# A change to a kernel

A Trainium2 kernel in raw Bass. Each change is traced through the code before it is run; then its result is given, and at the end why.

## The inputs

From the reference program:

~~~python
kernel_name = 'mk_xattn_ffn_d1_seqx_r4_2a9f97'
~~~

The reference program's inputs, by name, type and shape:

~~~text
x: float32 [4, 512, 512]
ctx_512: float32 [4, 512, 128]
L0_xattn_Wq: float32 [128, 128]
L0_xattn_Wk: float32 [128, 128]
L0_xattn_gamma_raw: float32 []
L0_ffn_router_w: float32 [8, 512]
L0_ffn_gate_w: float32 [8, 512, 352]
L0_ffn_up_w: float32 [8, 512, 352]
L0_ffn_down_w: float32 [8, 352, 512]
L0_ffn_s_gate_w: float32 [512, 704]
L0_ffn_s_gate_b: float32 [704]
L0_ffn_s_up_w: float32 [512, 704]
L0_ffn_s_up_b: float32 [704]
L0_ffn_s_down_w: float32 [704, 512]
L0_ffn_s_down_b: float32 [512]
~~~

## The kernel

This version passes the check below. Parts that the changes do not touch are left out, as marked.

~~~python
from contextlib import ExitStack
import concourse.bass as bass
from concourse import mybir
F32 = mybir.dt.float32
F16 = mybir.dt.float16
I32 = mybir.dt.int32
U32 = mybir.dt.uint32
ALU = mybir.AluOpType
ACT = mybir.ActivationFunctionType
AX = mybir.AxisListType
P = 128
NB, S, D = 4, 512, 512
TB = S // P
NT = NB * TB
T = NB * S
C = 128
KD = D // P
E, TOPK = 8, 2
I = 352
SI = 704
HEADS = 4
EPS = 1e-5
KTH = int(S * 0.3)
WIN = 8
PROBES = 5
ACT_TILES = 2
START_Z, SPAN_Z = 0.507, 1.5
XS, WS, HS = 16.0, 64.0, 4.0
XW = XS * WS
HW = HS * WS
DOWN_ROWS = [0, 128, I - P]
DOWN_ZERO = [0, 0, 2 * P - (I - P)]
SH_ROWS = [0, 128, 256, 384, 512, SI - P]
SH_ZERO = [0, 0, 0, 0, 0, 5 * P - (SI - P)]
DC, SC = len(DOWN_ROWS), len(SH_ROWS)
GU = 2 * I
GU_HI, GU_LO = 0, KD * GU
DN_HI, DN_LO = 2 * KD * GU, 2 * KD * GU + DC * D
EW = DN_LO + DC * D
SH = (E - 2) * EW
SG_HI, SG_LO = SH, SH + KD * 2 * SI
SD_HI, SD_LO = SH + 2 * KD * 2 * SI, SH + 2 * KD * 2 * SI + SC * D
BLOCKS = T * TOPK // P + E - 1
HEAD_BLOCKS = 3
RING = 8
TABLE_AT = [(0, 10), (10, 21), (21, 2 * NT)]
DUMMY = T
def weight_units():
    units = []
    for c in range(KD):
        for n, w in enumerate(("s_gate", "s_up")):
            units.append(([(w, None, c * P, SI)], SG_HI + (2 * c + n) * SI, SG_LO + (2 * c + n) * SI, SI, 0))
    for q in range(SC):
        units.append(([("s_down", None, SH_ROWS[q], D)], SD_HI + q * D, SD_LO + q * D, D, SH_ZERO[q]))
    for e in range(E):
        b = e * EW
        for c in range(KD):
            units.append(([("gate", e, c * P, I), ("up", e, c * P, I)], b + GU_HI + c * GU, b + GU_LO + c * GU, GU, 0))
        for q in range(DC):
            units.append(([("down", e, DOWN_ROWS[q], D)], b + DN_HI + q * D, b + DN_LO + q * D, D, DOWN_ZERO[q]))
    return units
UNITS = weight_units()
EARLY = 2 * KD
PER_EXPERT = KD + DC
LATE = EARLY + SC + (E - 2) * PER_EXPERT
LAST = LATE + PER_EXPERT
UNITS_AT = [SC + 10, 12, 10, 10]
assert EARLY + sum(UNITS_AT) == LATE
BY_POOL = LAST - EARLY
def stage_counts():
    at, early, out = [0, 0], [0] * 4, []
    for n, (src, *_) in enumerate(UNITS):
        if n < EARLY:
            early[n % 4] += 16 * len(src)
            out.append(early[n % 4])
        else:
            at[n % 2] += 16 * len(src)
            out.append(at[n % 2])
    return out
STAGED = stage_counts()
def build(nc, x, ctx_in, wq, wk, gamma, router, gate, up, down, s_gate, s_gate_b, s_up, s_up_b, s_down, s_down_b,
          out, xn_dram):
    es = ExitStack()
    def sb(name, shape, dt=F32):
        return es.enter_context(nc.sbuf_tensor(name, shape, dt))
    def sem(name):
        return es.enter_context(nc.semaphore(name))
    dram = {"gate": gate, "up": up, "down": down, "s_gate": s_gate, "s_up": s_up, "s_down": s_down}
    W = sb("W", [P, E * EW], F16)
    sim = sb("sim", [P, TB, S])
# ... lines 91 to 93 left out
    xb = sb("xb", [P, TB, D])
    xn = sb("xn", [P, 2, 2 * D], F16)
    ysh = sb("ysh", [P, 2, D])
# ... lines 97 to 99 left out
    stage = sb("stage", [P, 2, SI])
    below = sb("below", [P, S])
    sdb = sb("sdb", [P, 2, D], F16)
    ident = sb("ident", [P, P])
# ... lines 104 to 110 left out
    gam = sb("gam", [P, 4])
# ... lines 112 to 136 left out
    early = hS[:, :, :, :].rearrange("p s c t -> p (s c t)").bitcast(F32)[:, 0:4 * SI].rearrange("p (a n) -> p a n", a=4)
# ... lines 138 to 143 left out
    def rv(at, n):
        return rt[:, at:at + n]
# ... lines 146 to 181 left out
    bank = [es.enter_context(nc.psum_tensor(f"bank{i}", [P, 512], F32)) for i in range(8)]
# ... lines 183 to 191 left out
    d_stage = [sem(f"d_stage{i}") for i in range(2)]
# ... lines 193 to 201 left out
    s_rw = sem("s_rw")
    s_gam = sem("s_gam")
    s_cT = sem("s_cT")
    s_cTc = sem("s_cTc")
# ... lines 206 to 210 left out
    s_x1 = sem("s_x1")
# ... lines 212 to 217 left out
    s_xT = sem("s_xT")
    s_lg = sem("s_lg")
    s_lgc = sem("s_lgc")
# ... lines 221 to 224 left out
    s_hlo = sem("s_hlo")
    s_yps = sem("s_yps")
    s_y = sem("s_y")
    s_whi = sem("s_whi")
    s_wlo = sem("s_wlo")
    s_wloD = sem("s_wloD")
    s_cnt = sem("s_cnt")
# ... lines 232 to 255 left out
    N_CONST = 12
    @block.sync
    def _(sp):
        sp.dma_start(below[:, 0:C], wq).then_inc(d_w, 16)
        sp.dma_start(below[:, C:2 * C], wk).then_inc(d_w, 16)
        sp.dma_start(kT[:, :].rearrange("p (t c) -> p t c", t=TB), ctx_in[0].rearrange("(t p) c -> p t c", p=P)).then_inc(d_ctx, 16)
        def load_early(n):
            if n >= 4:
                sp.wait_ge(s_wloD, n - 3)
            (name, e, row, cols), = UNITS[n][0]
            sp.dma_start(early[:, n % 4, 0:cols], dram[name][row:row + P, :]).then_inc(d_early[n % 4], 16)
        for n in range(4):
            load_early(n)
        sp.dma_start(gam[:, 0:1], gamma.to_broadcast([P, 1])).then_inc(d_in, 16)
        sp.dma_start(ysh[0:E, 0, :], router).then_inc(d_in, 16)
        sp.dma_start(ysh[0:1, 1, :], s_down_b).then_inc(d_in, 16)
        for n, v in enumerate((s_gate_b, s_up_b)):
            for q in range(SC):
                sp.dma_start(bias[:, n, q:q + 1], v[SH_ROWS[q]:SH_ROWS[q] + P, :]).then_inc(d_in, 16)
        sp.dma_start(xb[:, :, :], x[0].rearrange("(t p) d -> p t d", p=P)).then_inc(d_x, 16)
        for n in range(4, EARLY):
            load_early(n)
        sp.wait_ge(s_zero, 1)
        sp.dma_start(xn_dram[DUMMY:DUMMY + P, :], xn[:, 0, :]).then_inc(d_zero, 16)
        sp.dma_start(out[DUMMY:DUMMY + P, :], ylast[:, 0, :]).then_inc(d_zero, 16)
        for b in range(NB):
            if b + 1 < NB:
                sp.wait_ge(s_sim, TB * (b + 1))
                sp.dma_start(kT[:, :].rearrange("p (t c) -> p t c", t=TB), ctx_in[b + 1].rearrange("(t p) c -> p t c", p=P)).then_inc(d_ctx, 16)
            for t in range(TB):
                g = TB * b + t
                sp.wait_ge(s_x1, g + 1)
                sp.dma_start(out[g * P:(g + 1) * P, :], xb[:, t, :]).then_inc(d_x1, 16)
            for t in range(TB):
                g = TB * b + t
                sp.wait_ge(s_nlo, g + 1)
                sp.dma_start(xn_dram[g * P:(g + 1) * P, :], xn[:, t % 2, :]).then_inc(d_xn[t % 2], 16)
            if b + 1 < NB:
                sp.dma_start(xb[:, :, :], x[b + 1].rearrange("(t p) d -> p t d", p=P)).then_inc(d_x, 16)
        sp.wait_ge(d_x1, 16 * NT)
        for i in range(2):
            sp.wait_ge(d_xn[i], 16 * NT // 2)
        sp.wait_ge(d_zero, 32)
    @block.gpsimd
    def _(pool):
        chain = [0]
        def link(ins):
            chain[0] += 1
            ins.then_inc(s_pool, 1)
            pool.wait_ge(s_pool, chain[0])
# ... lines 306 to 308 left out
        pool.wait_ge(s_const, 1)
        pool.tensor_copy(ident16[:, :], ident[:, :]).then_inc(s_const, 1)
        link(pool.memset(row0[:, :], 0.0))
        pool.memset(row0[0:1, :], 1.0).then_inc(s_const, 1)
# ... lines 313 to 315 left out
        units = iter(range(EARLY, LAST))
        def split_lo(n):
            src, hi, lo, cols, zero = UNITS[n]
            st = stage[:, n % 2, 0:cols]
            pool.wait_ge(s_whi, n + 1)
            link(pool.tensor_scalar(st, st, WS, 1.0, ALU.mult, ALU.mult))
            last = pool.tensor_tensor(W[:, lo:lo + cols], st, W[:, hi:hi + cols], ALU.subtract)
            if zero:
                link(last)
                link(pool.memset(W[0:zero, hi:hi + cols], 0.0))
                last = pool.memset(W[0:zero, lo:lo + cols], 0.0)
            last.then_inc(s_wlo, 1)
        def split_some(k):
            for _ in range(k):
                split_lo(next(units))
        def power(n):
            pool.wait_ge(s_var, n + 1)
            pool.tensor_tensor(rstd[:, :], pw[:, 0, :], pw[:, 1, :], ALU.pow).then_inc(s_rstd, 1)
        def add_shared(b, t, src):
            g = TB * b + t
            pool.wait_ge(s_y, g + 1)
            pool.wait_ge(d_x1, 16 * TB * (b + 1))
            pool.dma_start(out[g * P:(g + 1) * P, :], src[:, t % 2, :], accum_op=ALU.add).then_inc(d_y[t % 2], 16)
        def xn_lo(b, t):
            g = TB * b + t
            pool.wait_ge(s_nhi, g + 1)
            pool.tensor_tensor(xn[:, t % 2, D:2 * D], xb[:, t, :], xn[:, t % 2, 0:D], ALU.subtract).then_inc(s_nlo, 1)
        for b in range(NB):
            power(3 * b)
            power(3 * b + 1)
            split_some(UNITS_AT[b])
            pool.wait_ge(s_bad, b + 1)
            pool.partition_all_reduce(bad[:, 1:2], bad[:, 0:1], P, bass.bass_isa.ReduceOp.max).then_inc(s_badr, 1)
            if b:
                add_shared(b - 1, 0, ysh)
                add_shared(b - 1, 1, ysh)
            power(3 * b + 2)
            if b:
                add_shared(b - 1, 2, ysh)
            xn_lo(b, 0)
            xn_lo(b, 1)
            if b:
                add_shared(b - 1, 3, ysh)
            xn_lo(b, 2)
            xn_lo(b, 3)
        pool.wait_ge(s_A, NT)
        pool.iota(iota, [[1, P]], base=0, channel_multiplier=0, allow_small_or_imprecise_dtypes=True).then_inc(s_const, 1)
        pool.iota(io8, [[1, E]], base=0, channel_multiplier=0, allow_small_or_imprecise_dtypes=True).then_inc(s_const, 1)
        pool.iota(tok1, [[P, NT]], base=1, channel_multiplier=1, allow_small_or_imprecise_dtypes=True).then_inc(s_const, 1)
# ... lines 365 to 376 left out
        def gather(j, p):
            link2(pool.tensor_copy(gidx[:, p:p + 1], idx[:, bass.ds(j, 1)]), s_gi, j + 1)
            pool.indirect_dma_start(out=xg[p], out_offset=None, in_=xn_dram,
                                    in_offset=bass.IndirectOffsetOnAxis(ap=gidx[:, p:p + 1], axis=0)).then_inc(d_xg[p], 16)
        def scatter(j, m, p):
            if isinstance(j, int) and j == 0:
                for i in range(2):
                    pool.wait_ge(d_y[i], 16 * NT // 2)
            pool.wait_ge(s_y2, j + 1)
            if not (isinstance(j, int) and j == 0):
                pool.wait_ge(d_sc[1 - p], 16 * (m + 1) if p else 16 * m)
            link2(pool.tensor_copy(sidx[:, p:p + 1], idx[:, bass.ds(j, 1)]), s_si, j + 1)
            pool.indirect_dma_start(out=out, out_offset=bass.IndirectOffsetOnAxis(ap=sidx[:, p:p + 1], axis=0),
                                    in_=y2[:, p, :], in_offset=None, compute_op=ALU.add).then_inc(d_sc[p], 16)
        def link2(ins, s, v):
            ins.then_inc(s, 1)
            pool.wait_ge(s, v)
            pool.sem_inc(s_held, 1)
# ... lines 395 to 400 left out
        def step(j, m, p, fetch=True):
            if fetch:
                pool.wait_ge(s_x2ps, j + 1)
                gather(j + 2, p)
            if not (isinstance(j, int) and j == 0):
                scatter(j - 1, m if p else m - 1, 1 - p)
# ... lines 407 to 410 left out
    @block.scalar
    def _(act):
        loads = iter(range(EARLY, len(UNITS)))
        def load_unit(n):
            if n >= len(UNITS):
                return
            if n - 2 >= LAST:
                act.wait_ge(s_wloD, EARLY + n - 2 - LAST + 1)
            elif n - 2 >= EARLY:
                act.wait_ge(s_wlo, n - 2 - EARLY + 1)
            at = 0
            for name, e, row, cols in UNITS[n][0]:
                src = dram[name] if e is None else dram[name][e]
                act.dma_start(stage[:, n % 2, at:at + cols], src[row:row + P, :]).then_inc(d_stage[n % 2], 16)
                at += cols
        def split_hi(n):
            src, hi, lo, cols, zero = UNITS[n]
            if n == LATE:
                act.wait_ge(s_gu, NB * SC)
            if n == LAST:
                act.wait_ge(s_yps, NT)
            act.wait_ge(d_stage[n % 2], STAGED[n])
            act.activation(W[:, hi:hi + cols], stage[:, n % 2, 0:cols], ACT.Copy, scale=WS).then_inc(s_whi, 1)
            load_unit(n + 1)
        def split_some(k):
            for _ in range(k):
                split_hi(next(loads))
        load_unit(EARLY)
        act.wait_ge(s_wT, 1)
        act.activation(wqT[:, :], bank[0][:, 0:C], ACT.Copy).then_inc(s_wTc, 1)
        act.activation(wkT[:, :], bank[0][:, C:2 * C], ACT.Copy).then_inc(s_wTc, 1)
        def early_hi(n):
            src, hi, lo, cols, zero = UNITS[n]
            act.wait_ge(d_early[n % 4], STAGED[n])
            act.activation(W[:, hi:hi + cols], early[:, n % 4, 0:cols], ACT.Copy, scale=WS).then_inc(s_whi, 1)
        def small_inputs():
            act.wait_ge(s_wT, 2)
            act.activation(rwT[:, 0, :, :], bank[2][:, 0:KD * E].rearrange("p (c e) -> p c e", c=KD), ACT.Copy, scale=WS).then_inc(s_wTc, 1)
            act.wait_ge(d_in, 16 * (3 + 2 * SC))
            act.wait_ge(s_zero, 2)
            act.activation(sdb[0:1, 0, :], ysh[0:1, 1, :], ACT.Copy, scale=HW).then_inc(s_wTc, 1)
            act.activation(gam[:, 1:2], gam[:, 0:1], ACT.Sigmoid).then_inc(s_gam, 1)
        def proj(b):
            act.wait_ge(s_cT, 2 * b + 1)
            act.activation(qT[:, :], bank[0][:, :], ACT.Copy).then_inc(s_cTc, 1)
            act.wait_ge(s_cT, 2 * b + 2)
            act.activation(qT[:, :], bank[0][:, :], ACT.Copy).then_inc(s_cTc, 1)
            act.activation(kT[:, :], bank[1][:, :], ACT.Copy).then_inc(s_cTc, 1)
        def scores(b, t):
            g = TB * b + t
            act.wait_ge(s_sim, g + 1)
            if b:
                act.wait_ge(s_AT, TB * b)
                act.wait_ge(s_x1, TB * (b - 1) + t + 1)
            act.activation(sim[:, t, :], bank[t % 2][:, :], ACT.Copy).then_inc(s_simc, 1)
        def sig_scores(b, t):
            g = TB * b + t
            act.wait_ge(s_simc, g + 1)
            if g >= 2:
                act.wait_ge(s_A, g - 1)
            act.activation(sigA[:, t % 2, :], sim[:, t, :], ACT.Sigmoid, scale=1.0 / ((C / HEADS) ** 0.5 * HEADS)).then_inc(s_sigA, 1)
        def sh_sig(b, q):
            n = SC * b + q
            act.wait_ge(s_gu, n + 1)
            if n >= 2:
                act.wait_ge(s_hlo, n - 1)
            act.activation(sgt[:, q % 2, :], bank[4 + 2 * (q % 2)][:, :], ACT.Silu, bias=bias[:, 0, q:q + 1],
                           scale=1.0 / XW).then_inc(s_sg, 1)
        def sh_hi(b, q):
            n = SC * b + q
            act.wait_ge(s_t2, n + 1)
            if b and q == 0:
                act.wait_ge(s_yps, TB * b)
            act.activation(hS[:, 0, q, :], sgt[:, q % 2, :], ACT.Copy, scale=HS / XW).then_inc(s_hhi, 1)
        def xn_hi(b, t):
            g = TB * b + t
            act.wait_ge(s_xn, g + 1)
            if g >= 2:
                act.wait_ge(d_xn[t % 2], 16 * (g // 2))
                act.wait_ge(s_xnT, g - 1)
            else:
                act.wait_ge(d_zero, 32)
            act.activation(xn[:, t % 2, 0:D], xb[:, t, :], ACT.Copy).then_inc(s_nhi, 1)
        def x_T(b, t):
            g = TB * b + t
            act.wait_ge(s_xnT, g + 1)
            if b and t == 0:
                act.wait_ge(s_gu, SC * b)
            act.activation(xT[:, :, :, t * P:(t + 1) * P].rearrange("p s c t -> p (s c) t"),
                           bank[2 + t % 2][:, :].bitcast(F16).rearrange("p (c t) -> p c t", c=2 * KD), ACT.Copy).then_inc(s_xT, 1)
        def count(b, it):
            act.wait_ge(s_probe, PROBES * b + it + 1)
            for t in range(TB - ACT_TILES, TB):
                act.activation(signs[:, t - (TB - ACT_TILES), :], sim[:, t, :], ACT.Sign, bias=nprobe[:, t:t + 1],
                               accum_out=probe[:, 1, t:t + 1]).then_inc(s_cnt, 1)
        def shared_out(b, t, dst):
            g = TB * b + t
            act.wait_ge(s_yps, g + 1)
            if dst is ysh and g >= 2 or t >= 2:
                act.wait_ge(d_y[t % 2], 16 * (g // 2))
            act.activation(dst[:, t % 2, :], bank[4 + t][:, :], ACT.Copy, scale=1.0 / HW).then_inc(s_y, 1)
        proj(0)
        for t in range(TB):
            scores(0, t)
        small_inputs()
        for n in range(EARLY):
            early_hi(n)
        for b in range(NB):
            sig_scores(b, 0)
            sig_scores(b, 1)
            k = UNITS_AT[b]
            for it in range(PROBES):
                count(b, it)
                if b:
                    sh_sig(b - 1, it)
                    if it:
                        sh_hi(b - 1, it - 1)
                split_some(k // PROBES + (it < k % PROBES))
            if b:
                sh_sig(b - 1, SC - 1)
                sh_hi(b - 1, SC - 2)
                sh_hi(b - 1, SC - 1)
            if b + 1 < NB:
                proj(b + 1)
            sig_scores(b, 2)
            sig_scores(b, 3)
            if b:
                shared_out(b - 1, 0, ysh)
                shared_out(b - 1, 1, ysh)
            if b + 1 < NB:
                for t in range(TB):
                    scores(b + 1, t)
            if b:
                shared_out(b - 1, 2, ysh)
            xn_hi(b, 0)
            xn_hi(b, 1)
            x_T(b, 0)
            x_T(b, 1)
            if b:
                shared_out(b - 1, 3, ysh)
            xn_hi(b, 2)
            xn_hi(b, 3)
            x_T(b, 2)
            x_T(b, 3)
        sh_sig(NB - 1, 0)
        for q in range(SC):
            if q + 1 < SC:
                sh_sig(NB - 1, q + 1)
            if q == 0:
                act.wait_ge(s_top2, 1)
                act.activation(wt[:, 0, :], wt[:, 1, :], ACT.Sigmoid, scale=1.0 / XW).then_inc(s_wt, 1)
                act.wait_ge(s_wt, 1)
                act.activation(wt[:, 1, :], wt[:, 1, :], ACT.Sigmoid, scale=-1.0 / XW).then_inc(s_wt, 1)
            sh_hi(NB - 1, q)
        split_some(PER_EXPERT)
# ... lines 566 to 571 left out
        def routed_sig(j, p):
            act.wait_ge(s_gu2, j + 1)
            act.activation(sg2[:, p, :], bank[4 + 2 * p][:, 0:I], ACT.Silu, scale=1.0 / XW).then_inc(s_sig2, 1)
        def routed_h(j, p):
            act.wait_ge(s_h2ps, j + 1)
            if not (isinstance(j, int) and j < 2):
                act.wait_ge(s_y2ps, j - 1)
            act.activation(hT2[:, 0, :, p, :], bank[1][:, 0:DC * P].rearrange("p (c t) -> p c t", c=DC), ACT.Copy).then_inc(s_h2hi, 1)
        def routed_y(j, m, p):
            act.wait_ge(s_y2ps, j + 1)
            if not (isinstance(j, int) and j < 2):
                act.wait_ge(d_sc[p], 16 * m)
            act.activation(y2[:, p, :], bank[2 + p][:, :], ACT.Copy, scale=wcol[:, bass.ds(j, 1)]).then_inc(s_y2, 1)
        def step(j, m, p, fetch=True):
            first_block = isinstance(j, int) and j == 0
            if not first_block:
                routed_h(j - 1, 1 - p)
            routed_sig(j, p)
            if not first_block:
                routed_y(j - 1, m if p else m - 1, 1 - p)
# ... lines 592 to 597 left out
    def _(pe):
        pe.wait_ge(s_const, 1)
        pe.wait_ge(d_w, 32)
        pe.transpose(bank[0][:, 0:C], below[:, 0:C], ident[:, :])
        pe.transpose(bank[0][:, C:2 * C], below[:, C:2 * C], ident[:, :]).then_inc(s_wT, 1)
        def transpose_router():
            pe.wait_ge(d_in, 16 * (3 + 2 * SC))
            for c in range(KD):
                last = pe.transpose(bank[2][:, c * E:(c + 1) * E], ysh[0:E, 0, c * P:(c + 1) * P], ident[0:E, 0:E])
            last.then_inc(s_wT, 1)
        def proj(b):
            pe.wait_ge(d_ctx, 16 * (b + 1))
            if b == 0:
                pe.wait_ge(s_wTc, 2)
            else:
                pe.wait_ge(s_simc, TB * b)
                pe.wait_ge(s_lgc, b - 1) if b > 1 else None
            for t in range(TB):
                last = pe.transpose(bank[0][:, t * P:(t + 1) * P], kT[:, t * C:(t + 1) * C], ident[:, :])
            last.then_inc(s_cT, 1)
            pe.wait_ge(s_cTc, 3 * b + 1)
            pe.matmul(bank[0][:, :], wqT[:, :], qT[:, :], start=True, stop=True)
            pe.matmul(bank[1][:, :], wkT[:, :], qT[:, :], start=True, stop=True).then_inc(s_cT, 1)
        def scores(b, t):
            g = TB * b + t
            if t < 2:
                pe.wait_ge(s_cTc, 3 * b + 3)
            else:
                pe.wait_ge(s_simc, g - 1)
            pe.matmul(bank[t % 2][:, :], qT[:, t * P:(t + 1) * P], kT[:, :], start=True, stop=True).then_inc(s_sim, 1)
        def transpose_A(b, t):
            g = TB * b + t
            if t == 0:
                pe.wait_ge(s_A, TB * (b + 1))
            if b and t < 2:
                pe.wait_ge(s_xT, TB * b)
            elif t == 0:
                pe.wait_ge(s_rw, 1)
            if t >= 2:
                pe.wait_ge(s_x1, g - 1)
            for m in range(TB):
                last = pe.transpose(bank[2 + t % 2][:, m * P:(m + 1) * P], sim[:, m, t * P:(t + 1) * P], ident[:, :])
            last.then_inc(s_AT, 1)
        def transpose_xn(b, t):
            g = TB * b + t
            pe.wait_ge(s_nlo, g + 1)
            if t >= 2:
                pe.wait_ge(s_xT, g - 1)
            o = bank[2 + t % 2][:, :].bitcast(F16)
            for c in range(2 * KD):
                last = pe.transpose(o[:, c * P:(c + 1) * P], xn[:, t % 2, c * P:(c + 1) * P], ident16[:, :])
            last.then_inc(s_xnT, 1)
        def logits(b):
            pe.wait_ge(s_xT, TB * (b + 1))
            pe.wait_ge(s_simc, min(TB * (b + 2), NT))
            for t in range(TB):
                o = bank[0][:, t * E:(t + 1) * E]
                for c in range(KD):
                    xh, xl = (xT[:, s, c, t * P:(t + 1) * P] for s in range(2))
                    pe.matmul(o, xh, rwT[:, 0, c, :], start=(c == 0), stop=False)
                    pe.matmul(o, xh, rwT[:, 1, c, :], start=False, stop=False)
                    last = pe.matmul(o, xl, rwT[:, 0, c, :], start=False, stop=(c == KD - 1))
            last.then_inc(s_lg, 1)
        def shared_up(b, q):
            n = SC * b + q
            if n == 0:
                pe.wait_ge(s_wloD, EARLY)
            if q == 0:
                pe.wait_ge(s_xT, TB * (b + 1))
            if q >= 2:
                pe.wait_ge(s_t2, n - 1)
            elif b:
                pe.wait_ge(s_y, TB * b - 2 + 2 * q)
            for w in range(2):
                o = bank[4 + 2 * (q % 2) + w][:, :]
                for c in range(KD):
                    at = (2 * c + w) * SI + SH_ROWS[q]
                    wh, wl = W[:, SG_HI + at:SG_HI + at + P], W[:, SG_LO + at:SG_LO + at + P]
                    pe.matmul(o, wh, xT[:, 0, c, :], start=(c == 0), stop=False)
                    pe.matmul(o, wh, xT[:, 1, c, :], start=False, stop=False)
                    last = pe.matmul(o, wl, xT[:, 0, c, :], start=False, stop=(c == KD - 1))
            last.then_inc(s_gu, 1)
        def shared_down(b, t):
            if b == 0 and t == 0:
                pe.wait_ge(s_wlo, SC)
            pe.wait_ge(s_hlo, SC * (b + 1))
            o = bank[4 + t][:, :]
            pe.matmul(o, row0[:, :], sdb[:, 0, :], start=True, stop=False)
            pe.matmul(o, row0[:, :], sdb[:, 1, :], start=False, stop=False)
            for q in range(SC):
                hh, hl = (hS[:, s, q, t * P:(t + 1) * P] for s in range(2))
                wh, wl = W[:, SD_HI + q * D:SD_HI + (q + 1) * D], W[:, SD_LO + q * D:SD_LO + (q + 1) * D]
                pe.matmul(o, hh, wh, start=False, stop=False)
                pe.matmul(o, hh, wl, start=False, stop=False)
                last = pe.matmul(o, hl, wh, start=False, stop=(q == SC - 1))
            last.then_inc(s_yps, 1)
# ... lines 694 to 705 left out
        def table(n0, n1):
            for n in range(n0, n1):
                pe.wait_ge(s_oneh, n + 1)
                if n == 0:
                    pe.wait_ge(s_lgc, NB)
                pe.matmul(bank[0][:, 0:2 * BLOCKS], oneh[:, n % RING, :],
                          valh[:, n % RING, :, :].rearrange("p k b -> p (k b)"),
                          start=(n == 0), stop=(n == 2 * NT - 1)).then_inc(s_tabp, 1)
        proj(0)
        for t in range(TB):
            scores(0, t)
        transpose_router()
        for b in range(NB):
            if b:
                for q in range(SC):
                    shared_up(b - 1, q)
            if b + 1 < NB:
                proj(b + 1)
            transpose_A(b, 0)
            transpose_A(b, 1)
            if b:
                shared_down(b - 1, 0)
            transpose_A(b, 2)
            transpose_A(b, 3)
            if b:
                shared_down(b - 1, 1)
            if b + 1 < NB:
# ... lines 733 to 751 left out
        def routed_x(j, m, p):
            pe.wait_ge(d_xg[p], 16 * (m + 1))
            if isinstance(j, int) and j == 0:
                pe.wait_ge(s_route, 1)
            else:
                pe.wait_ge(s_x2, j)
            o = bank[0][:, :].bitcast(F16)
            for c in range(2 * KD):
                last = pe.transpose(o[:, c * P:(c + 1) * P], xg[p][:, c * P:(c + 1) * P], ident16[:, :])
            last.then_inc(s_x2ps, 1)
# ... lines 762 to 779 left out
        def routed_hT(j, p):
            pe.wait_ge(s_h2, j + 1)
            if not (isinstance(j, int) and j == 0):
                pe.wait_ge(s_h2lo, j)
            for c in range(DC):
                last = pe.transpose(bank[1][:, c * P:(c + 1) * P], h2[:, p, DOWN_ROWS[c]:DOWN_ROWS[c] + P], ident[:, :])
            last.then_inc(s_h2ps, 1)
# ... lines 787 to 798 left out
        def where(j):
            return pe.value_load(wbase[0:1, bass.ds(j, 1)], min_val=0, max_val=(E - 1) * EW)
        def step(j, m, p, fetch=True):
# ... lines 802 to 806 left out
            if first_block:
                pe.wait_ge(s_wlo, BY_POOL)
                pe.wait_ge(s_wloD, EARLY + PER_EXPERT)
            routed_up(j, p, where(j))
            if not first_block:
# ... lines 812 to 818 left out
    def _(dve):
        chain = [0]
        def link(ins):
            chain[0] += 1
            ins.then_inc(s_chain, 1)
            dve.wait_ge(s_chain, chain[0])
        dve.memset(xn[:, 0, :], 0.0).then_inc(s_zero, 1)
        dve.memset(sdb[:, :, :], 0.0).then_inc(s_zero, 1)
        def weight_lo(n, st):
            src, hi, lo, cols, zero = UNITS[n]
            dve.wait_ge(s_whi, n + 1)
            last = dve.scalar_tensor_tensor(W[:, lo:lo + cols], st, WS, W[:, hi:hi + cols], ALU.mult, ALU.subtract)
            if zero:
                link(last)
                link(dve.memset(W[0:zero, hi:hi + cols], 0.0))
                last = dve.memset(W[0:zero, lo:lo + cols], 0.0)
            last.then_inc(s_wloD, 1)
        dve.wait_ge(d_in, 16 * (3 + 2 * SC))
        dve.wait_ge(s_wTc, 4)
        dve.scalar_tensor_tensor(rwT[:, 1, :, :], bank[2][:, 0:KD * E].rearrange("p (c e) -> p c e", c=KD), WS,
                                 rwT[:, 0, :, :], ALU.mult, ALU.subtract)
        dve.scalar_tensor_tensor(sdb[0:1, 1, :], ysh[0:1, 1, :], HW, sdb[0:1, 0, :], ALU.mult, ALU.subtract).then_inc(s_rw, 1)
        dve.tensor_scalar(biasS[:, :, :], bias[:, :, :], XW, None, ALU.mult)
        dve.wait_ge(s_gam, 1)
        dve.wait_ge(s_const, 5)
        dve.tensor_scalar(gam[:, 2:3], gam[:, 1:2], -1.0, 1.0, ALU.mult, ALU.add)
        link(dve.tensor_scalar(gam[:, 3:4], gam[:, 1:2], 0.5, None, ALU.mult))
        for n in range(EARLY):
            weight_lo(n, early[:, n % 4, 0:UNITS[n][3]])
        def variance(src, n, eps):
            for t in range(TB):
                last = dve.bn_stats(stats[:, t, :], src[:, t, :])
            link(last)
            for t in range(TB):
                last = dve.bn_aggr(mv[:, t, :], stats[:, t, :])
            link(last)
            dve.tensor_scalar(pw[:, 0, :], mv[:, :, 1], eps, None, ALU.add).then_inc(s_var, 1)
            dve.wait_ge(s_rstd, n + 1)
        def threshold_start(b):
            dve.wait_ge(s_simc, TB * (b + 1))
            variance(sim, 3 * b, 1e-30)
            link(dve.tensor_tensor(dif[:, 0, :], mv[:, :, 1], rstd[:, :], ALU.mult))
            dve.scalar_tensor_tensor(probe[:, 0, :], dif[:, 0, :], START_Z, mv[:, :, 0], ALU.mult, ALU.add)
            dve.scalar_tensor_tensor(lo_[:, 0, :], dif[:, 0, :], -SPAN_Z, mv[:, :, 0], ALU.mult, ALU.add)
            dve.scalar_tensor_tensor(hi_[:, 0, :], dif[:, 0, :], SPAN_Z, mv[:, :, 0], ALU.mult, ALU.add)
            dve.memset(lo_[:, 1, :], float(S))
            link(dve.memset(hi_[:, 1, :], 0.0))
            dve.tensor_scalar(nprobe[:, :], probe[:, 0, :], -1.0, None, ALU.mult).then_inc(s_probe, 1)
        def threshold_probe(b, it):
            for t in range(TB - ACT_TILES):
                last = dve.tensor_scalar(above[:, t, :], sim[:, t, :], probe[:, 0, t:t + 1], None, ALU.is_ge, ALU.add,
                                         accum_out=probe[:, 1, t:t + 1])
            link(last)
            dve.wait_ge(s_cnt, ACT_TILES * (PROBES * b + it + 1))
            acts = probe[:, 1, TB - ACT_TILES:TB]
            link(dve.tensor_scalar(acts, acts, 0.5, S / 2, ALU.mult, ALU.add))
            dve.tensor_scalar(msk[:, 0, :], probe[:, 1, :], KTH - WIN / 2, None, ALU.is_ge)
            link(dve.tensor_scalar(msk[:, 1, :], probe[:, 1, :], KTH - WIN / 2, None, ALU.is_lt))
            for k, end in enumerate((lo_, hi_)):
                for w in range(2):
                    last = dve.copy_predicated(end[:, w, :], msk[:, k, :].bitcast(U32), probe[:, w, :])
            link(last)
            if it < PROBES - 1:
                link(dve.tensor_tensor(dif[:, :, :], lo_[:, :, :], hi_[:, :, :], ALU.subtract))
                link(dve.reciprocal(dif[:, 1, :], dif[:, 1, :]))
                link(dve.tensor_tensor(dif[:, 0, :], dif[:, 0, :], dif[:, 1, :], ALU.mult))
                link(dve.scalar_tensor_tensor(dif[:, 0, :], lo_[:, 1, :], KTH - WIN / 2 - 0.5, dif[:, 0, :], ALU.subtract, ALU.mult))
                dve.tensor_tensor(nprobe[:, :], dif[:, 0, :], lo_[:, 0, :], ALU.subtract)
                dve.tensor_tensor(probe[:, 0, :], lo_[:, 0, :], dif[:, 0, :], ALU.subtract).then_inc(s_probe, 1)
                dve.wait_ge(s_probe, PROBES * b + it + 2)
# ... lines 889 to 903 left out
        def threshold_below(t):
            if t < TB - ACT_TILES:
                link(dve.tensor_scalar(below[:, :], sim[:, t, :], hi_[:, 0, t:t + 1], -3e38, ALU.is_ge, ALU.mult))
                link(dve.tensor_tensor(below[:, :], below[:, :], sim[:, t, :], ALU.add))
            else:
                link(dve.tensor_scalar(below[:, :], sim[:, t, :], hi_[:, 0, t:t + 1], None, ALU.is_ge, ALU.add,
                                       accum_out=hi_[:, 1, t:t + 1]))
                link(dve.scalar_tensor_tensor(below[:, :], below[:, :], -3e38, sim[:, t, :], ALU.mult, ALU.add))
            link(dve.max(top[:, t, :], below[:, :]))
# ... lines 913 to 935 left out
        def layer_norm_x(b):
            dve.wait_ge(d_x, 16 * (b + 1))
            variance(xb, 3 * b + 1, EPS)
            link(dve.tensor_scalar(aff[:, 0, :], rstd[:, :], gam[:, 2:3], None, ALU.mult))
            link(dve.scalar_tensor_tensor(aff[:, 1, :], mv[:, :, 0], -1.0, aff[:, 0, :], ALU.mult, ALU.mult))
            link(dve.tensor_scalar(aff[:, 0, :], aff[:, 0, :], 1.0, None, ALU.add))
            for t in range(TB):
                last = dve.tensor_scalar(xb[:, t, :], xb[:, t, :], aff[:, 0, t:t + 1], aff[:, 1, t:t + 1], ALU.mult, ALU.add)
            link(last)
        def mask(b):
            for t in range(TB):
                g = TB * b + t
                dve.wait_ge(s_sigA, g + 1)
                dve.scalar_tensor_tensor(sim[:, t, :], sim[:, t, :], thr[:, t:t + 1], sigA[:, t % 2, :], ALU.is_ge,
                                         ALU.mult).then_inc(s_A, 1)
        def residual(b):
            dve.wait_ge(s_A, TB * (b + 1))
            for t in range(TB):
                g = TB * b + t
                link(dve.scalar_tensor_tensor(xb[:, t, :], sim[:, t, :], gam[:, 3:4], xb[:, t, :], ALU.mult, ALU.add))
                dve.wait_ge(s_AT, g + 1)
                dve.scalar_tensor_tensor(xb[:, t, :], bank[2 + t % 2][:, :], gam[:, 3:4], xb[:, t, :], ALU.mult,
                                         ALU.add).then_inc(s_x1, 1)
            dve.wait_ge(s_x1, TB * (b + 1))
        def normalise(b):
            variance(xb, 3 * b + 2, EPS)
            link(dve.tensor_scalar(rstd[:, :], rstd[:, :], XS, None, ALU.mult))
            link(dve.scalar_tensor_tensor(aff[:, 1, :], mv[:, :, 0], -1.0, rstd[:, :], ALU.mult, ALU.mult))
            dve.wait_ge(d_x1, 16 * TB * (b + 1))
            for t in range(TB):
                dve.tensor_scalar(xb[:, t, :], xb[:, t, :], rstd[:, t:t + 1], aff[:, 1, t:t + 1], ALU.mult,
                                  ALU.add).then_inc(s_xn, 1)
        def largest_logits(b):
            dve.wait_ge(s_lg, b + 1)
            tiles = slice(TB * b, TB * (b + 1))
            dve.tensor_copy(lg[:, tiles, :], bank[0][:, 0:TB * E].rearrange("p (t e) -> p t e", t=TB)).then_inc(s_lgc, 1)
            dve.wait_ge(s_lgc, b + 1)
            for g in range(TB * b, TB * (b + 1)):
                last = dve.max(mx[:, g, :], lg[:, g, :])
            link(last)
            for g in range(TB * b, TB * (b + 1)):
                last = dve.max_index(mxi[:, g, :], mx[:, g, :], lg[:, g, :])
            link(last)
        def shared_lo(b, q):
            n = SC * b + q
            dve.wait_ge(s_hhi, n + 1)
            dve.scalar_tensor_tensor(hS[:, 1, q, :], sgt[:, q % 2, :], HS / XW, hS[:, 0, q, :], ALU.mult,
                                     ALU.subtract).then_inc(s_hlo, 1)
        def shared_hidden(b, q):
            n = SC * b + q
            if q:
                shared_lo(b, q - 1)
            dve.wait_ge(s_sg, n + 1)
            dve.scalar_tensor_tensor(sgt[:, q % 2, :], bank[5 + 2 * (q % 2)][:, :], biasS[:, 1, q:q + 1], sgt[:, q % 2, :],
                                     ALU.add, ALU.mult).then_inc(s_t2, 1)
            if q == SC - 1:
                shared_lo(b, q)
        for b in range(NB):
            threshold_start(b)
            if b:
                largest_logits(b - 1)
            for it in range(PROBES):
                threshold_probe(b, it)
                if b:
                    shared_hidden(b - 1, it)
                if it == 0:
                    layer_norm_x(b)
# ... lines 1003 to 1063 left out
        def routed_x(j, p):
            dve.wait_ge(s_x2ps, j + 1)
            if not (isinstance(j, int) and j < 2):
                dve.wait_ge(s_gu2, j - 1)
            dve.tensor_copy(xT2[:, p, :, :, :].rearrange("p s c t -> p (s c t)").bitcast(F32), bank[0][:, :]).then_inc(s_x2, 1)
        def routed_hidden(j, p):
            dve.wait_ge(s_sig2, j + 1)
            if not (isinstance(j, int) and j < 2):
                dve.wait_ge(s_h2ps, j - 1)
            dve.scalar_tensor_tensor(h2[:, p, :], bank[5 + 2 * p][:, 0:I], HS / XW, sg2[:, p, :], ALU.mult,
                                     ALU.mult).then_inc(s_h2, 1)
        def routed_h(j, p):
            dve.wait_ge(s_h2hi, j + 1)
            dve.tensor_tensor(hT2[:, 1, :, p, :], bank[1][:, 0:DC * P].rearrange("p (c t) -> p c t", c=DC),
                              hT2[:, 0, :, p, :], ALU.subtract).then_inc(s_h2lo, 1)
        def step(j, m, p, fetch=True):
            first_block = isinstance(j, int) and j == 0
            if not first_block:
                routed_h(j - 1, 1 - p)
            if first_block or not (isinstance(j, int) and j == BLOCKS - 1):
                routed_x(j + 1, 1 - p)
            routed_hidden(j, p)
# ... lines 1086 to 1092 left out
def run_blocks(eng, step):
    for j in range(HEAD_BLOCKS):
        step(j, j // 2, j % 2)
    with eng.Fori(0, (BLOCKS - HEAD_BLOCKS - 2) // 2) as i:
        step(2 * i + HEAD_BLOCKS, i + HEAD_BLOCKS // 2, 1)
        step(2 * i + (HEAD_BLOCKS + 1), i + (HEAD_BLOCKS // 2 + 1), 0)
    for j in (BLOCKS - 2, BLOCKS - 1):
        step(j, j // 2, j % 2, fetch=False)
def kernel(**inputs):
# ... lines 1102 to 1112 left out
    for name, shape in shapes.items():
        arrays[name + "_in"] = np.ascontiguousarray(inputs[name]).reshape(shape)
        args.append(nc.dram_tensor(name + "_in", shape, F32, kind="ExternalInput").ap())
    out = nc.dram_tensor("out_dram", (T + P, D), F32, kind="ExternalOutput").ap()
    xn_dram = nc.dram_tensor("xn_dram", (T + P, 2 * D), mybir.dt.float16, kind="Internal").ap()
# ... lines 1118 to 1121 left out
~~~

## The check

Each version is built for the chip and then run in the instruction-level simulator with its race detector on. The run must end, and the outputs must be finite and agree with the reference within bounds. A version can fail by a data race, a semaphore race, a deadlock, NaN or inf, wrong values, a read of memory that it has not written, or a refusal by the build. The simulator fills memory that was never written with NaN and refuses most reads of bytes that still belong to an earlier tile. The race detector takes semaphore waits and drains, with what follows from them, as order. Queue order serves between TensorE's matmuls and transposes, except in the row-tile case below; on another engine it does not order a compute instruction's write after an earlier compute instruction's read, whatever the distance. It also counts as data races, when nothing orders them, two engines on one PSUM bank and 32-partition quadrant, reads included; two matmuls from different row tiles of one tiling mode into one bank and quadrant; and two Pool instructions in which different Q7 cores both read or both write the same 16 partitions, the cores being counted from each operand's start partition. A wait on an engine's compute instruction covers its earlier compute instructions. Most reads of SBUF or PSUM bytes last written under another tensor's name are refused, padding included.

## Change 1, to the kernel above

~~~diff
--- before.py
+++ after.py
@@ -44,6 +44,7 @@
 HEAD_BLOCKS = 3
 RING = 8
 TABLE_AT = [(0, 10), (10, 21), (21, 2 * NT)]
+AT_BANK = [2, 3, 0, 1]
 DUMMY = T
 def weight_units():
     units = []
@@ -64,8 +65,9 @@
 PER_EXPERT = KD + DC
 LATE = EARLY + SC + (E - 2) * PER_EXPERT
 LAST = LATE + PER_EXPERT
-UNITS_AT = [SC + 10, 12, 10, 10]
-assert EARLY + sum(UNITS_AT) == LATE
+UNITS_AT = [([3, 2, 2, 2, 2], [], 2, 3), ([1] * 5, [1, 1, 1, 1, 0], 1, 1), ([1] * 5, [1, 1, 1, 0, 0], 1, 1), ([1] * 5, [1, 1, 1, 1, 0], 1, 1)]
+IN_WINDOW = [sum(a) + sum(b) + c + d for a, b, c, d in UNITS_AT]
+assert EARLY + sum(IN_WINDOW) == LATE
 BY_POOL = LAST - EARLY
 def stage_counts():
     at, early, out = [0, 0], [0] * 4, []
@@ -273,6 +275,20 @@
             for q in range(SC):
                 sp.dma_start(bias[:, n, q:q + 1], v[SH_ROWS[q]:SH_ROWS[q] + P, :]).then_inc(d_in, 16)
         sp.dma_start(xb[:, :, :], x[0].rearrange("(t p) d -> p t d", p=P)).then_inc(d_x, 16)
+        units = iter(range(EARLY, len(UNITS)))
+        def load_units(k):
+            for _ in range(k):
+                n = next(units)
+                if n - 2 >= LAST:
+                    sp.wait_ge(s_wloD, EARLY + n - 2 - LAST + 1)
+                elif n - 2 >= EARLY:
+                    sp.wait_ge(s_wlo, n - 2 - EARLY + 1)
+                at = 0
+                for name, e, row, cols in UNITS[n][0]:
+                    src = dram[name] if e is None else dram[name][e]
+                    sp.dma_start(stage[:, n % 2, at:at + cols], src[row:row + P, :]).then_inc(d_stage[n % 2], 16)
+                    at += cols
+        load_units(2)
         for n in range(4, EARLY):
             load_early(n)
         sp.wait_ge(s_zero, 1)
@@ -282,6 +298,7 @@
             if b + 1 < NB:
                 sp.wait_ge(s_sim, TB * (b + 1))
                 sp.dma_start(kT[:, :].rearrange("p (t c) -> p t c", t=TB), ctx_in[b + 1].rearrange("(t p) c -> p t c", p=P)).then_inc(d_ctx, 16)
+            load_units(IN_WINDOW[b] - (2 if b == 0 else 0))
             for t in range(TB):
                 g = TB * b + t
                 sp.wait_ge(s_x1, g + 1)
@@ -292,6 +309,7 @@
                 sp.dma_start(xn_dram[g * P:(g + 1) * P, :], xn[:, t % 2, :]).then_inc(d_xn[t % 2], 16)
             if b + 1 < NB:
                 sp.dma_start(xb[:, :, :], x[b + 1].rearrange("(t p) d -> p t d", p=P)).then_inc(d_x, 16)
+        load_units(2 * PER_EXPERT)
         sp.wait_ge(d_x1, 16 * NT)
         for i in range(2):
             sp.wait_ge(d_xn[i], 16 * NT // 2)
@@ -341,23 +359,27 @@
             pool.wait_ge(s_nhi, g + 1)
             pool.tensor_tensor(xn[:, t % 2, D:2 * D], xb[:, t, :], xn[:, t % 2, 0:D], ALU.subtract).then_inc(s_nlo, 1)
         for b in range(NB):
+            counted, chunked, masked, ended = UNITS_AT[b]
             power(3 * b)
+            split_some(counted[0])
             power(3 * b + 1)
-            split_some(UNITS_AT[b])
+            split_some(sum(counted[1:]) + sum(chunked))
             pool.wait_ge(s_bad, b + 1)
             pool.partition_all_reduce(bad[:, 1:2], bad[:, 0:1], P, bass.bass_isa.ReduceOp.max).then_inc(s_badr, 1)
+            split_some(masked)
             if b:
                 add_shared(b - 1, 0, ysh)
                 add_shared(b - 1, 1, ysh)
             power(3 * b + 2)
-            if b:
-                add_shared(b - 1, 2, ysh)
             xn_lo(b, 0)
             xn_lo(b, 1)
             if b:
-                add_shared(b - 1, 3, ysh)
+                add_shared(b - 1, 2, ysh)
             xn_lo(b, 2)
             xn_lo(b, 3)
+            if b:
+                add_shared(b - 1, 3, ysh)
+            split_some(ended)
         pool.wait_ge(s_A, NT)
         pool.iota(iota, [[1, P]], base=0, channel_multiplier=0, allow_small_or_imprecise_dtypes=True).then_inc(s_const, 1)
         pool.iota(io8, [[1, E]], base=0, channel_multiplier=0, allow_small_or_imprecise_dtypes=True).then_inc(s_const, 1)
@@ -411,18 +433,6 @@
     @block.scalar
     def _(act):
         loads = iter(range(EARLY, len(UNITS)))
-        def load_unit(n):
-            if n >= len(UNITS):
-                return
-            if n - 2 >= LAST:
-                act.wait_ge(s_wloD, EARLY + n - 2 - LAST + 1)
-            elif n - 2 >= EARLY:
-                act.wait_ge(s_wlo, n - 2 - EARLY + 1)
-            at = 0
-            for name, e, row, cols in UNITS[n][0]:
-                src = dram[name] if e is None else dram[name][e]
-                act.dma_start(stage[:, n % 2, at:at + cols], src[row:row + P, :]).then_inc(d_stage[n % 2], 16)
-                at += cols
         def split_hi(n):
             src, hi, lo, cols, zero = UNITS[n]
             if n == LATE:
@@ -431,11 +441,9 @@
                 act.wait_ge(s_yps, NT)
             act.wait_ge(d_stage[n % 2], STAGED[n])
             act.activation(W[:, hi:hi + cols], stage[:, n % 2, 0:cols], ACT.Copy, scale=WS).then_inc(s_whi, 1)
-            load_unit(n + 1)
         def split_some(k):
             for _ in range(k):
                 split_hi(next(loads))
-        load_unit(EARLY)
         act.wait_ge(s_wT, 1)
         act.activation(wqT[:, :], bank[0][:, 0:C], ACT.Copy).then_inc(s_wTc, 1)
         act.activation(wkT[:, :], bank[0][:, C:2 * C], ACT.Copy).then_inc(s_wTc, 1)
@@ -450,9 +458,10 @@
             act.wait_ge(s_zero, 2)
             act.activation(sdb[0:1, 0, :], ysh[0:1, 1, :], ACT.Copy, scale=HW).then_inc(s_wTc, 1)
             act.activation(gam[:, 1:2], gam[:, 0:1], ACT.Sigmoid).then_inc(s_gam, 1)
-        def proj(b):
+        def context_T(b):
             act.wait_ge(s_cT, 2 * b + 1)
             act.activation(qT[:, :], bank[0][:, :], ACT.Copy).then_inc(s_cTc, 1)
+        def proj(b):
             act.wait_ge(s_cT, 2 * b + 2)
             act.activation(qT[:, :], bank[0][:, :], ACT.Copy).then_inc(s_cTc, 1)
             act.activation(kT[:, :], bank[1][:, :], ACT.Copy).then_inc(s_cTc, 1)
@@ -509,49 +518,58 @@
             if dst is ysh and g >= 2 or t >= 2:
                 act.wait_ge(d_y[t % 2], 16 * (g // 2))
             act.activation(dst[:, t % 2, :], bank[4 + t][:, :], ACT.Copy, scale=1.0 / HW).then_inc(s_y, 1)
+        context_T(0)
         proj(0)
         for t in range(TB):
             scores(0, t)
         small_inputs()
-        for n in range(EARLY):
+        for n in range(4):
             early_hi(n)
         for b in range(NB):
+            counted, chunked, masked, ended = UNITS_AT[b]
             sig_scores(b, 0)
             sig_scores(b, 1)
-            k = UNITS_AT[b]
             for it in range(PROBES):
                 count(b, it)
+                split_some(counted[it])
+                if b == 0 and it in (1, 2):
+                    early_hi(2 * it + 2)
+                    early_hi(2 * it + 3)
                 if b:
                     sh_sig(b - 1, it)
                     if it:
                         sh_hi(b - 1, it - 1)
-                split_some(k // PROBES + (it < k % PROBES))
+                    split_some(chunked[it])
+                if b + 1 < NB and it == 1:
+                    context_T(b + 1)
+                if b + 1 < NB and it == 2:
+                    proj(b + 1)
             if b:
                 sh_sig(b - 1, SC - 1)
                 sh_hi(b - 1, SC - 2)
                 sh_hi(b - 1, SC - 1)
-            if b + 1 < NB:
-                proj(b + 1)
             sig_scores(b, 2)
             sig_scores(b, 3)
+            split_some(masked)
             if b:
                 shared_out(b - 1, 0, ysh)
                 shared_out(b - 1, 1, ysh)
             if b + 1 < NB:
                 for t in range(TB):
                     scores(b + 1, t)
-            if b:
-                shared_out(b - 1, 2, ysh)
             xn_hi(b, 0)
             xn_hi(b, 1)
+            if b:
+                shared_out(b - 1, 2, ysh)
             x_T(b, 0)
             x_T(b, 1)
-            if b:
-                shared_out(b - 1, 3, ysh)
             xn_hi(b, 2)
             xn_hi(b, 3)
+            if b:
+                shared_out(b - 1, 3, ysh)
             x_T(b, 2)
             x_T(b, 3)
+            split_some(ended)
         sh_sig(NB - 1, 0)
         for q in range(SC):
             if q + 1 < SC:
@@ -605,23 +623,28 @@
             for c in range(KD):
                 last = pe.transpose(bank[2][:, c * E:(c + 1) * E], ysh[0:E, 0, c * P:(c + 1) * P], ident[0:E, 0:E])
             last.then_inc(s_wT, 1)
-        def proj(b):
+        def context_T(b):
             pe.wait_ge(d_ctx, 16 * (b + 1))
             if b == 0:
                 pe.wait_ge(s_wTc, 2)
             else:
                 pe.wait_ge(s_simc, TB * b)
-                pe.wait_ge(s_lgc, b - 1) if b > 1 else None
+                if b > 1:
+                    pe.wait_ge(s_lgc, b - 1)
             for t in range(TB):
                 last = pe.transpose(bank[0][:, t * P:(t + 1) * P], kT[:, t * C:(t + 1) * C], ident[:, :])
             last.then_inc(s_cT, 1)
+        def proj(b):
             pe.wait_ge(s_cTc, 3 * b + 1)
             pe.matmul(bank[0][:, :], wqT[:, :], qT[:, :], start=True, stop=True)
             pe.matmul(bank[1][:, :], wkT[:, :], qT[:, :], start=True, stop=True).then_inc(s_cT, 1)
         def scores(b, t):
             g = TB * b + t
+            if t == 0:
+                pe.wait_ge(s_cTc, 3 * b + 3)
             if t < 2:
-                pe.wait_ge(s_cTc, 3 * b + 3)
+                if b:
+                    pe.wait_ge(s_x1, TB * (b - 1) + t + 3)
             else:
                 pe.wait_ge(s_simc, g - 1)
             pe.matmul(bank[t % 2][:, :], qT[:, t * P:(t + 1) * P], kT[:, :], start=True, stop=True).then_inc(s_sim, 1)
@@ -629,14 +652,15 @@
             g = TB * b + t
             if t == 0:
                 pe.wait_ge(s_A, TB * (b + 1))
-            if b and t < 2:
-                pe.wait_ge(s_xT, TB * b)
-            elif t == 0:
-                pe.wait_ge(s_rw, 1)
-            if t >= 2:
-                pe.wait_ge(s_x1, g - 1)
+                if b:
+                    pe.wait_ge(s_xT, TB * b)
+                else:
+                    pe.wait_ge(s_rw, 1)
+                pe.wait_ge(s_cTc, 3 * min(b + 2, NB))
+                if b:
+                    pe.wait_ge(s_lgc, b)
             for m in range(TB):
-                last = pe.transpose(bank[2 + t % 2][:, m * P:(m + 1) * P], sim[:, m, t * P:(t + 1) * P], ident[:, :])
+                last = pe.transpose(bank[AT_BANK[t]][:, m * P:(m + 1) * P], sim[:, m, t * P:(t + 1) * P], ident[:, :])
             last.then_inc(s_AT, 1)
         def transpose_xn(b, t):
             g = TB * b + t
@@ -711,6 +735,7 @@
                 pe.matmul(bank[0][:, 0:2 * BLOCKS], oneh[:, n % RING, :],
                           valh[:, n % RING, :, :].rearrange("p k b -> p (k b)"),
                           start=(n == 0), stop=(n == 2 * NT - 1)).then_inc(s_tabp, 1)
+        context_T(0)
         proj(0)
         for t in range(TB):
             scores(0, t)
@@ -719,14 +744,16 @@
             if b:
                 for q in range(SC):
                     shared_up(b - 1, q)
-            if b + 1 < NB:
-                proj(b + 1)
-            transpose_A(b, 0)
-            transpose_A(b, 1)
-            if b:
+                    if b + 1 < NB and q == 1:
+                        context_T(b + 1)
+                    if b + 1 < NB and q == 2:
+                        proj(b + 1)
                 shared_down(b - 1, 0)
-            transpose_A(b, 2)
-            transpose_A(b, 3)
+            else:
+                context_T(1)
+                proj(1)
+            for t in range(TB):
+                transpose_A(b, t)
             if b:
                 shared_down(b - 1, 1)
             if b + 1 < NB:
@@ -843,8 +870,6 @@
         dve.wait_ge(s_const, 5)
         dve.tensor_scalar(gam[:, 2:3], gam[:, 1:2], -1.0, 1.0, ALU.mult, ALU.add)
         link(dve.tensor_scalar(gam[:, 3:4], gam[:, 1:2], 0.5, None, ALU.mult))
-        for n in range(EARLY):
-            weight_lo(n, early[:, n % 4, 0:UNITS[n][3]])
         def variance(src, n, eps):
             for t in range(TB):
                 last = dve.bn_stats(stats[:, t, :], src[:, t, :])
@@ -954,7 +979,7 @@
                 g = TB * b + t
                 link(dve.scalar_tensor_tensor(xb[:, t, :], sim[:, t, :], gam[:, 3:4], xb[:, t, :], ALU.mult, ALU.add))
                 dve.wait_ge(s_AT, g + 1)
-                dve.scalar_tensor_tensor(xb[:, t, :], bank[2 + t % 2][:, :], gam[:, 3:4], xb[:, t, :], ALU.mult,
+                dve.scalar_tensor_tensor(xb[:, t, :], bank[AT_BANK[t]][:, :], gam[:, 3:4], xb[:, t, :], ALU.mult,
                                          ALU.add).then_inc(s_x1, 1)
             dve.wait_ge(s_x1, TB * (b + 1))
         def normalise(b):
@@ -991,11 +1016,14 @@
             if q == SC - 1:
                 shared_lo(b, q)
         for b in range(NB):
+            if b:
+                largest_logits(b - 1)
             threshold_start(b)
-            if b:
-                largest_logits(b - 1)
             for it in range(PROBES):
                 threshold_probe(b, it)
+                if b == 0 and 2 * it < EARLY:
+                    for n in (2 * it, 2 * it + 1):
+                        weight_lo(n, early[:, n % 4, 0:UNITS[n][3]])
                 if b:
                     shared_hidden(b - 1, it)
                 if it == 0:
~~~

### Trace

1. Diff hunks in order.
   - Constants: `AT_BANK`. `UNITS_AT` becomes tuples (counted, chunked, masked, ended), with `IN_WINDOW` sums.
   - SP: `load_units` takes over the stage loads (`stage`, `d_stage`, waits on `s_wlo`/`s_wloD`). 2 units come before `load_early(4..7)`, then a share per window, then `2 * PER_EXPERT`.
   - Pool: splits are spread over the window, and `add_shared` 2 and 3 move later.
   - ACT: `load_unit` is removed. `proj` is split into `context_T` and `proj` (bank 0, bank 1, `qT`, `kT`, `s_cTc`). Only four `early_hi` precede the window loop; 4 to 7 go inside it (`s_whi`). `shared_out` moves.
   - PE: `context_T`/`proj` move earlier, `scores` waits change, and `transpose_A` uses banks 2, 3, 0, 1 with new waits (`s_cTc`, `s_lgc`). `shared_down(b-1, 0)` moves before `transpose_A`.
   - DVE: `weight_lo` of the early units moves after the probes, `residual` reads `AT_BANK[t]`, and `largest_logits` precedes `threshold_start`.

2. Constants. KD = 4, EARLY = 8, SC = 6, DC = 3, PER_EXPERT = 7, LATE = 8 + 6 + 42 = 56. Window 0: 11 + 0 + 2 + 3 = 16. Window 1: 5 + 4 + 1 + 1 = 11. Window 2: 5 + 3 + 1 + 1 = 10. Window 3: 11. The sum is 48 and 8 + 48 = 56, so the assert holds. SP issues 2 + 14 + 11 + 10 + 11 + 14 = 62 units, and `len(UNITS)` = 8 + 6 + 56 = 70, with 70 - 8 = 62. No `StopIteration` follows, and the build is not stopped here.

3. Stage loads at the start. `load_units(2)` issues units 8 and 9 with no wait, since n - 2 = 6 and 7 are below EARLY. Both are shared-down units, one source each: `d_stage[0]` and `d_stage[1]` each reach 16, which matches `STAGED[8]` and `STAGED[9]`. Unit 10 goes to slot 0 again, behind `sp.wait_ge(s_wlo, n - 2 - EARLY + 1)` = 1. `STAGED[10]` is 32, so only unit 10's own transfer can complete that count.

4. ACT at the start. `context_T(0)` waits `s_cT` 1, and `proj(0)` waits 2; the PE issues `context_T(0)` and `proj(0)` in the same order. Scores 0 to 3 then pass. `small_inputs` needs `d_in`, issued by SP before any blocking wait. `early_hi(0..3)` reads four slots loaded without waiting. After this `s_whi` = 4. In the old order it was 8 here.

5. ACT in window 0, trip it = 0: `count(0, 0)`, then `split_some(counted[0])` with `counted[0]` = 3. `split_hi(8)` and `split_hi(9)` find their stages loaded and raise `s_whi` to 5 and then 6. `split_hi(10)` runs `act.wait_ge(d_stage[n % 2], STAGED[n])`, which is `d_stage[0] >= 32`. Is unit 10's load issued by then?

6. That load needs `s_wlo >= 1`, so Pool must finish `split_lo(8)`. Pool does `power(0)` (needs `s_var` 1 from DVE's first variance, which waits for `s_simc` 4) and then `split_some(3)`. `split_lo(8)` still says `pool.wait_ge(s_whi, n + 1)`, which is `s_whi >= 9`. The diff leaves that line alone. The printed increments of `s_whi` are `split_hi` and `early_hi`, both on ACT. ACT has reached 6 and stands in `split_hi(10)`. The next increments are unit 10 itself (7), and units 11, 12 and early 4, 5 only in trip it = 1. So Pool waits for ACT, ACT for SP's load of unit 10, and SP for Pool. This cycle closes with nothing outside it able to break it.

7. Could the count have been meant differently? In the old order, eight early conversions came first, so unit 8 was the ninth increment and n + 1 was exact. Now unit 8 is the fifth increment. Even without the stall, the count would name the wrong unit for units 8 onwards while early 4 to 7 are outstanding. The mismatch comes from the reorder, and the block is met at unit 10.

8. SP's own place in the queue, tested separately. After `load_units(2)`, SP runs `load_early(4..7)` with `sp.wait_ge(s_wloD, n - 3)`: values 1, 2, 3, 4. DVE does `weight_lo(0)` and `weight_lo(1)` after `threshold_probe(0, 0)`. `count(0, 0)` on ACT precedes the splits, so the probe passes and `s_wloD` = 2. `load_early(4)` and `load_early(5)` go out. `load_early(6)` needs 3, from `weight_lo(2)`, which stands after `threshold_probe(0, 1)`.

9. `threshold_probe(0, 1)` waits `s_cnt >= 4`, given by `count(0, 1)` on ACT. That call follows `split_hi(10)` in ACT's stream. Unit 10's load is in `load_units(14)`, behind `load_early(6)` in SP's stream. So SP waits for DVE, DVE for ACT and ACT for SP: a second cycle, independent of the Pool count. Step 6 named SP as waiting on `s_wlo`; more exactly, SP stops earlier, at `s_wloD >= 3`, and never reaches that wait. Either cycle alone holds ACT.

10. Is a race met before the stop? The PE runs `context_T(1)` in window 0: it waits `s_simc` 4, so ACT has copied bank 0 out, and `d_ctx` 32, whose load waits `s_sim` 4 and so follows the score matmuls' reads of `kT`. `proj(1)` then waits `s_cTc >= 4`, given by ACT's `context_T(1)` in trip 1, never reached. The PE therefore never gets to `transpose_A`, and the new use of banks 0 and 1 does not execute.

11. DVE before the stop: `weight_lo(0)` and `weight_lo(1)` wait `s_whi` 1 and 2, raised by `early_hi(0)` and `early_hi(1)`. The reload of early slots 0 and 1 waits `s_wloD` 1 and 2, after DVE's read; DVE's wait on ACT's conversion covers ACT's read too. `layer_norm_x(0)` needs `d_x` 16, issued before `load_units(2)`, and `rstd` from `power(1)`. Pool issues `power(3 * b + 1)` after `split_some(counted[0])`, so it too is stuck behind `split_lo(8)`: DVE halts in the variance of `layer_norm_x(0)`, another arm of the same knot. No unordered access shows up.

12. Remaining places, briefly. `scores(b, t)` for t < 2 waits `s_x1 >= TB * (b - 1) + t + 3` only when b is non-zero. For b = 1 that gives 3 and 4, matching the `residual` reads of banks 0 and 1 at t = 2 and 3 of window 0. `transpose_A` waits `s_lgc >= b` before overwriting bank 0, and DVE now reads logits ahead of `threshold_start`. These close, and execution does not reach them.

13. Weighing. The hang is certain on every schedule: ACT needs unit 10 in trip 0. Its load is queued behind `load_early(6)`, which needs a DVE step behind `count(0, 1)`; and the freeing of slot 0 needs `s_whi >= 9` with the count at 6. Nothing that runs beforehand was found unordered or unwritten. The forecast is a deadlock in window 0.

Verdict before the run: it deadlocks (chance of passing: 2 in 100).

### Result

The version deadlocked.

~~~text
DeadlockException: Deadlock detected!
simulate(): machine quiescent with 39 timeline(s) still parked — deadlock:
  core 0 I-1580: parked on SemWait { wait: SyncWait { sync_type: semaphore, id: 106, ant_name: Some("d_ctx"), wait_mode: sem_ge_imm, wait_value: Some(32), wait_reg: None }, receive_overhead_ns: 12 }
  core 0 I-335: parked on SemWait { wait: SyncWait { sync_type: semaphore, id: 153, ant_name: Some("s_whi"), wait_mode: sem_ge_imm, wait_value: Some(9), wait_reg: None }, receive_overhead_ns: 35 }
  core 0 I-4616: parked on SemWait { wait: SyncWait { sync_type: semaphore, id: 138, ant_name: Some("s_rstd"), wait_mode: sem_ge_imm, wait_value: Some(2), wait_reg: None }, receive_overhead_ns: 7 }
[cut]
~~~

## Trying a fix

Steps 6, 9 and 11 found this: I-335 is Pool at `s_whi` 9, I-4616 DVE at `s_rstd` 2, I-1580 the PE at `d_ctx` 32; the message is cut. The repair tried here supplies counts in ACT's conversion order and loads in consumption order, including unit 23 behind the `xn` stores.

~~~diff
--- before.py
+++ after.py
@@ -81,4 +81,15 @@
     return out
 STAGED = stage_counts()
+def hi_counts():
+    units = iter(range(EARLY, len(UNITS)))
+    order = list(range(4))
+    for it, k in enumerate(UNITS_AT[0][0]):
+        for _ in range(k):
+            order.append(next(units))
+        if it in (1, 2):
+            order += [2 * it + 2, 2 * it + 3]
+    order += list(units)
+    return {n: at + 1 for at, n in enumerate(order)}
+HI_AT = hi_counts()
 def build(nc, x, ctx_in, wq, wk, gamma, router, gate, up, down, s_gate, s_gate_b, s_up, s_up_b, s_down, s_down_b,
           out, xn_dram):
@@ -289,6 +300,9 @@
                     sp.dma_start(stage[:, n % 2, at:at + cols], src[row:row + P, :]).then_inc(d_stage[n % 2], 16)
                     at += cols
-        load_units(2)
-        for n in range(4, EARLY):
+        load_units(sum(UNITS_AT[0][0][:2]))
+        for n in range(4, 6):
+            load_early(n)
+        load_units(UNITS_AT[0][0][2])
+        for n in range(6, EARLY):
             load_early(n)
         sp.wait_ge(s_zero, 1)
@@ -299,5 +313,5 @@
                 sp.wait_ge(s_sim, TB * (b + 1))
                 sp.dma_start(kT[:, :].rearrange("p (t c) -> p t c", t=TB), ctx_in[b + 1].rearrange("(t p) c -> p t c", p=P)).then_inc(d_ctx, 16)
-            load_units(IN_WINDOW[b] - (2 if b == 0 else 0))
+            load_units(IN_WINDOW[b] - (sum(UNITS_AT[0][0][:3]) + 1 if b == 0 else 0))
             for t in range(TB):
                 g = TB * b + t
@@ -310,4 +324,6 @@
             if b + 1 < NB:
                 sp.dma_start(xb[:, :, :], x[b + 1].rearrange("(t p) d -> p t d", p=P)).then_inc(d_x, 16)
+            if b == 0:
+                load_units(1)
         load_units(2 * PER_EXPERT)
         sp.wait_ge(d_x1, 16 * NT)
@@ -336,5 +352,5 @@
             src, hi, lo, cols, zero = UNITS[n]
             st = stage[:, n % 2, 0:cols]
-            pool.wait_ge(s_whi, n + 1)
+            pool.wait_ge(s_whi, HI_AT[n])
             link(pool.tensor_scalar(st, st, WS, 1.0, ALU.mult, ALU.mult))
             last = pool.tensor_tensor(W[:, lo:lo + cols], st, W[:, hi:hi + cols], ALU.subtract)
@@ -854,5 +870,5 @@
         def weight_lo(n, st):
             src, hi, lo, cols, zero = UNITS[n]
-            dve.wait_ge(s_whi, n + 1)
+            dve.wait_ge(s_whi, HI_AT[n])
             last = dve.scalar_tensor_tensor(W[:, lo:lo + cols], st, WS, W[:, hi:hi + cols], ALU.mult, ALU.subtract)
             if zero:
~~~

Unit 8 now waits for `s_whi` 5 and early unit 4 for 10. SP loads 8 to 12, early 4 and 5, 13 and 14, early 6 and 7, as ACT consumes them. Unit 23 needs `split_lo(21)`, behind `xn_lo(0, 3)` and the `xn` stores, so its load follows those stores. Window 0 still totals 7 + 8 + 1 = 16. The remaining risk is the moved PE and DVE work, never yet run, beside lines left out. Chance of passing: 77 in 100.

The patched version passed the check.

The pass confirms the new counts and the load order together; no run tested the unit 23 hunk alone, and the patched version was not run on a chip. The patch cures the fault. It keeps the moved work, but `ctx_in[1]` now loads behind units 10 to 14, and unit 23 behind the `xb` reload. The try credits steps 6, 9 and 11 with "the PE at `d_ctx` 32"; none of them finds it.

## Why change 1 failed

A count fixed for one order of increments need not hold for another, and an in-order stream must not hold a load behind a wait which that load feeds. Both rules come from the code. Before the change, all eight `early_hi` and `weight_lo` preceded the windows, and ACT issued its own stage loads. Unit 23 was a further cycle by the second rule: its slot is freed by `split_lo(21)`, behind `xn_lo`, which needs `d_x1` and `d_xn` stores that SP had queued after that load (not run). The Trainium skill's page on debugging hangs names unsatisfiable waits as a cause, so a chip would hang too (not run).

The trace in hindsight. The forecast was right, and its cause is the real one. Steps 6, 8 and 9 decided it. Step 6 has SP waiting for Pool, "SP for Pool"; it stops at `load_early(6)`, as step 9 corrected. Step 9's cycle is real as a chain of needs, but in the run DVE does not reach `threshold_probe(0, 1)` and so does not stand waiting for ACT there: it waits for Pool at `s_rstd` 2, as step 11 has it. Step 10 is right that the PE never gets to `transpose_A`, but false in "The PE runs `context_T(1)` in window 0" and in drawing the stop from `s_cTc >= 4` in `proj(1)`: the PE stops earlier, at the `d_ctx` 32 wait that opens `context_T(1)`, as the message shows. Missed was the third cycle, over unit 23 and the stores queued behind its load. All three cycles are gone in the patched version. The result confirms the Pool, DVE and PE stops; SP's and ACT's waits are not among the printed lines.

To carry over. When conversions counted by one semaphore are reordered, or loads move to another in-order queue, recount each absolute wait value and follow what now stands ahead of each load in that queue, up to the last unit of the window.
